# A change to a kernel

A Trainium2 kernel in raw Bass. Each change is traced through the code before it is run; then its result is given, and at the end why.

## The inputs

From the reference program:

~~~python
kernel_name = 'mk_dlrm_tower_d1_rec_r8_418a2e'
~~~

The reference program's inputs, by name, type and shape:

~~~text
dense_ctx: float32 [2048, 16]
ids: int32 [2048, 32]
tbl_0: float32 [1000, 16]
tbl_1: float32 [125000, 16]
tbl_2: float32 [12500, 16]
tbl_3: float32 [1000, 16]
tbl_4: float32 [1000, 16]
tbl_5: float32 [1250, 16]
tbl_6: float32 [125000, 16]
tbl_7: float32 [125000, 16]
tbl_8: float32 [12500, 16]
tbl_9: float32 [1000, 16]
tbl_10: float32 [125000, 16]
tbl_11: float32 [12500, 16]
tbl_12: float32 [1250, 16]
tbl_13: float32 [12500, 16]
tbl_14: float32 [1250, 16]
tbl_15: float32 [125000, 16]
tbl_16: float32 [1250, 16]
tbl_17: float32 [12500, 16]
tbl_18: float32 [1000, 16]
tbl_19: float32 [1250, 16]
tbl_20: float32 [1000, 16]
tbl_21: float32 [1000, 16]
tbl_22: float32 [12500, 16]
tbl_23: float32 [125000, 16]
tbl_24: float32 [12500, 16]
tbl_25: float32 [12500, 16]
tbl_26: float32 [125000, 16]
tbl_27: float32 [1000, 16]
tbl_28: float32 [12500, 16]
tbl_29: float32 [1250, 16]
tbl_30: float32 [1000, 16]
tbl_31: float32 [1250, 16]
W_top1: float32 [208, 512]
b_top1: float32 [512]
W_top2: float32 [512, 256]
b_top2: float32 [256]
W_top3: float32 [256, 1]
L0_rec_W0: float32 [32, 32, 64]
L0_rec_W1: float32 [32, 64, 64]
L0_rec_W2: float32 [32, 64, 64]
~~~

## The kernel

This version passes the check below. Lines that stand in the diff are not repeated here, as marked.

~~~python
from contextlib import ExitStack
import concourse.bass as bass
from concourse import mybir
import numpy as np
ALU = mybir.AluOpType
# ... lines 6 to 12 stand in the diff
DIM = 16
K = 64
BATCH = 2048
TILES = BATCH // P
SD = DIM // 2
COLS = SD * P
BLK = COLS // 2
SHIFTS = P // FIELDS
# ... lines 21 to 27 stand in the diff
POOL_CHUNKS = tuple(c for c in range(C1) if c % 4 == 3)
DVE_L = C1 - len(POOL_CHUNKS)
DVE_STEP = 2 * DVE_L + C0
# ... lines 31 to 46 stand in the diff
    return DVE_L + C0 * prepare + c - c // 4
def pool_index(layer, c):
    return c // 4 + (len(POOL_CHUNKS) if layer == L2 else 0)
def dve_before(s):
    return C0 + DVE_STEP * s
def first_layer_from(s, first):
    return 0 if first else dve_before(s - 1) + DVE_L
def last_in_buffer(i, ring, per_step):
    return i - ring if i >= ring else i + ring * ((per_step - 1 - i) // ring) - per_step
# ... lines 56 to 62 stand in the diff
        def psum(name, shape, dt=F32):
# ... lines 64 to 79 stand in the diff
        p_pool = sb("p_pool", [P, POOL_RING, COLS])
# ... lines 81 to 87 stand in the diff
        w0_s = sb("w0_s", [P, C0, K])
        w0_lb = sb("w0_lb", [HALF, K])
        w1_s = sb("w1_s", [P, C1, K])
        w2_s = sb("w2_s", [P, C1, K])
        wt1 = sb("wt1", [P, 3, H1])
        wt1_d = sb("wt1_d", [P, H1])
        wt2 = sb("wt2", [P, H1 // P, H2])
# ... lines 95 to 106 stand in the diff
        lo_gathered = sem("lo_gathered")
# ... lines 108 to 133 stand in the diff
            (w1_s[:], w1.rearrange("(c p) k -> p c k", p=P)),
            (w2_s[:], w2.rearrange("(c p) k -> p c k", p=P)),
            (wt2[:], w_top2.rearrange("(c p) n -> p c n", p=P)),
            (wt3[:], w_top3), (bt1[:], b_top1), (bt2[:], b_top2),
        ] + [(wt1[b * K:(b + 1) * K, n, :], w_top1[n * K:(n + 1) * K])
             for n in range(3) for b in range(2)]
        LOADED = 16 * (len(CONSTS) + 1)
        def a_tile(u, layer, n):
            half = C1 // 2
            if (n < half) == (layer == L1):
                return a_high[:, u, n % half, :]
            return a_low[:, n % half, :]
        block = ctx.enter_context(nc.Block())
        @block.sync
        def _(sp):
            for dst, src in CONSTS:
# ... lines 150 to 198 stand in the diff
                ).then_inc(hi_gathered, 16)
            def product(s, u, first, layer, c):
                i = pool_index(layer, c)
                if i == 0:
                    pool.wait_ge(x_ready[0], s + 1)
                if i == len(POOL_CHUNKS):
                    pool.wait_ge(x_ready[1], s + 1)
                if layer == L1:
                    pool.wait_ge(a_loaded[u][c // GROUP], a_loads(s, u))
                if not first or i >= POOL_RING:
                    pool.wait_ge(pool_used, POOL_STEP * s + last_in_buffer(i, POOL_RING, POOL_STEP) + 1)
                x = x1 if layer == L1 else x2
                nc.gpsimd.tensor_tensor(p_pool[:, i % POOL_RING, :], a_tile(u, layer, c), x[:],
                                        ALU.mult).then_inc(pool_made, 1)
            def products(s, u, first, n):
                layer = L1 if n < len(POOL_CHUNKS) else L2
                product(s, u, first, layer, POOL_CHUNKS[n % len(POOL_CHUNKS)])
            def even_step(s, t, first, gather):
                if gather:
                    pool.wait_ge(hi_loaded, 16 * (t + 2))
                for n in range(POOL_STEP):
                    products(s, 0, first, n)
                    if gather:
# ... lines 222 to 234 stand in the diff
                            gather_lo(f)
# ... lines 236 to 251 stand in the diff
                odd_step(2 * t + 1, t, True)
                even_step(2 * t + 2, t + 1, False, True)
            odd_step(2 * TILES - 3, TILES - 2, False)
            even_step(2 * TILES - 2, TILES - 1, False, False)
# ... lines 256 to 273 stand in the diff
                        last = nc.scalar.activation(x[half * K:(half + 1) * K, b * BLK:(b + 1) * BLK],
                                                    acc[n][b * K:(b + 1) * K, :], ACT.Relu)
                last.then_inc(x_ready[n], 1)
            def relu0(s, u, first, before):
                act.wait_ge(dve_used, first_layer_from(s, first) + C0)
                relu_both_halves(x1, 0)
                if u == 0 and not first:
                    act.wait_ge(z_made, 3 * before - 2)
                nc.scalar.activation(out_l[:, 0, u, :], acc[0][:], ACT.Relu).then_inc(relu_done[0], 1)
            def relu1(s, u, before):
                act.wait_ge(dve_used, dve_before(s) + DVE_L)
                act.wait_ge(pool_used, POOL_STEP * s + len(POOL_CHUNKS))
                relu_both_halves(x2, 1)
                if before is not None:
                    act.wait_ge(z_made, 3 * before)
                nc.scalar.activation(out_l[:, 1, u, :], acc[1][:], ACT.Relu).then_inc(relu_done[1], 1)
            def relu2(s, u, prepare, before):
                act.wait_ge(dve_used, dve_before(s) + 2 * DVE_L + C0 * prepare)
                act.wait_ge(pool_used, POOL_STEP * (s + 1))
# ... lines 293 to 346 stand in the diff
        @block.vector
        def _(dve):
            def slot_free(s, i, first):
                if not first or i < C0 or i >= DVE_RING:
                    dve.wait_ge(dve_used, dve_before(s) + last_in_buffer(i, DVE_RING, DVE_STEP) + 1)
            def product(s, u, first, prepare, layer, c):
                i = dve_index(layer, c, prepare)
                slot_free(s, i, first)
                if i == 0:
                    dve.wait_ge(x_ready[0], s + 1)
                if c == 0 and layer == L2:
                    dve.wait_ge(x_ready[1], s + 1)
                if layer == L1 and c % GROUP == 0:
                    dve.wait_ge(a_loaded[u][c // GROUP], a_loads(s, u))
                x = x1 if layer == L1 else x2
                nc.vector.tensor_tensor(p_dve[:, i % DVE_RING, :], a_tile(u, layer, c), x[:],
# ... lines 363 to 401 stand in the diff
                        sums(this, 0)
                if prepare:
                    for c in range(C0):
                        slot_free(s, DVE_L + c, first)
                        first_layer_product(s + 1, False, c, (DVE_L + c) % DVE_RING)
                for c in range(C1):
                    if c in POOL_CHUNKS:
                        continue
                    product(s, u, first, prepare, L2, c)
                    if c == SUM_AFTER and this is not None:
# ... lines 412 to 453 stand in the diff
                                            prod[:, b * BLK:(b + 1) * BLK], start=start, stop=stop)
                return last
            def chunk(s, prepare, layer, c):
                n, w = (1, w1_s[:, (c + C1 // 2) % C1, :]) if layer == L1 else (2, w2_s[:, c, :])
                if c == 0:
                    pe.wait_ge(relu_done[n], s)
                if c in POOL_CHUNKS:
                    i = pool_index(layer, c)
                    pe.wait_ge(pool_made, POOL_STEP * s + i + 1)
                    contract(n, w, p_pool[:, i % POOL_RING, :], c == 0, c == C1 - 1
                             ).then_inc(pool_used, 1)
                else:
                    i = dve_index(layer, c, prepare)
                    pe.wait_ge(dve_made, dve_before(s) + i + 1)
                    contract(n, w, p_dve[:, i % DVE_RING, :], c == 0, c == C1 - 1
                             ).then_inc(dve_used, 1)
            def first_layer_chunk(s, first, c, slot):
                n = P if c < C0 - 1 else HALF
                if c == 0 and not first:
                    pe.wait_ge(relu_done[0], s)
                pe.wait_ge(dve_made, first_layer_from(s, first) + c + 1)
                contract(0, w0_s[0:n, c, :], p_dve[0:n, slot, :], c == 0, c == C0 - 1
                         ).then_inc(dve_used, 1)
            def mlp1(t):
                pe.wait_ge(z_made, 3 * (t + 1))
                pe.wait_ge(dense_loaded, 16 * (t + 1))
# ... lines 480 to 488 stand in the diff
                pe.wait_ge(mlp_done, 3 * t + 1)
# ... lines 490 to 512 stand in the diff
                            mlp2(before)
                if prepare:
                    if before is not None:
                        mlp3(before)
                    for c in range(C0):
# ... lines 518 to 537 stand in the diff
def pairs():
    delta, m = np.divmod(np.arange(FIELDS * HALF), FIELDS)
# ... lines 540 to 550 stand in the diff
    raw = {k: np.asarray(v) for k, v in inputs.items()}
    m, h = pairs()
    w0 = raw["L0_rec_W0"]
    arrays = {"ids": raw["ids"]}
    arrays.update({f"tbl_{f}": raw[f"tbl_{f}"] for f in range(FIELDS)})
    arrays.update(
        dense_t=raw["dense_ctx"].T, w0_mh=w0[m, h], w0_hm=w0[h, m],
        w1=raw["L0_rec_W1"].reshape(FIELDS * K, K), w2=raw["L0_rec_W2"].reshape(FIELDS * K, K),
# ... lines 559 to 565 stand in the diff
    aps = {k[3:]: nc.dram_tensor(k, v.shape, mybir.dt.from_np(v.dtype), kind="ExternalInput").ap()
# ... lines 567 to 573 stand in the diff
~~~

## The check

Each version is built for the chip and then run in the instruction-level simulator with its race detector on. The run must end, and the outputs must be finite and agree with the reference within bounds. A version can fail by a data race, a semaphore race, a deadlock, NaN or inf, wrong values, a read of memory that it has not written, or a refusal by the build. The simulator fills memory that was never written with NaN and refuses most reads of bytes that still belong to an earlier tile. The race detector takes semaphore waits and drains, with what follows from them, as order. Queue order serves between TensorE's matmuls and transposes, except in the row-tile case below; on another engine it does not order a compute instruction's write after an earlier compute instruction's read, whatever the distance. It also counts as data races, when nothing orders them, two engines on one PSUM bank and 32-partition quadrant, reads included; two matmuls from different row tiles of one tiling mode into one bank and quadrant; and two Pool instructions in which different Q7 cores both read or both write the same 16 partitions, the cores being counted from each operand's start partition. A wait on an engine's compute instruction covers its earlier compute instructions. Most reads of SBUF or PSUM bytes last written under another tensor's name are refused, padding included.

## Change 1, to the kernel above

~~~diff
--- before.py
+++ after.py
@@ -6,7 +6,6 @@
 ACT = mybir.ActivationFunctionType
 AX_X = mybir.AxisListType.X
 F32 = mybir.dt.float32
-BF16 = mybir.dt.bfloat16
 I32 = mybir.dt.int32
 P = 128
 FIELDS = 32
@@ -21,7 +20,9 @@
 C0 = 5
 HALF = FIELDS // 2
 C1 = FIELDS * K // P
-SEL = 1 + C0
+TURNS = FIELDS * DIM // P
+X_ROWS = FIELDS + HALF
+QR_LOADS = 2 * SHIFTS + 1
 GROUP = 4
 H1, H2 = 512, 256
 DENSE = 16
@@ -31,16 +32,16 @@
 POOL_STEP = 2 * len(POOL_CHUNKS)
 DVE_RING = 6
 POOL_RING = 3
-ONE_BF16 = np.uint16(0x3F80)
 L1, L2 = "second layer", "third layer"
-TURN_AFTER = (0, 3)
-SPREAD_AFTER = {2: 0, 3: 1, 4: 2, 5: 3, 7: 4, 8: 5}
-R_KEPT = 3
-COPIED = 1 + R_KEPT
+TURN_AFTER = 1
 MLP1_AFTER, MLP2_AFTER = 9, 13
-SUM_AFTER, SPLIT_AFTER = 8, 1
-HI_AFTER = [range(2 * n, 2 * n + 2) for n in range(8)]
-LO_AFTER = [(), (), range(0, 2), range(2, 4), range(4, 7), range(7, 10), range(10, 13), range(13, 16)]
+SUM_AFTER = 8
+LO = 10
+HI = FIELDS - LO
+HI_AFTER = [range(0, 3), range(3, 6), range(6, 9), range(9, 12), range(12, 15), range(15, 18),
+            range(18, 20), range(20, 22)]
+LO_FROM = 3
+LO_AFTER = [()] * LO_FROM + [range(2 * n, 2 * n + 2) for n in range(5)]
 def dve_index(layer, c, prepare):
     if layer == L1:
         return c - c // 4
@@ -56,7 +57,7 @@
 def a_loads(s, u):
     return 16 * (s - u) + 32
 def build_kernel(nc, ids, tables, dense_t, w0_mh, w0_hm, w1, w2, w_top1, b_top1, w_top2, b_top2,
-                 w_top3, sel_r, ident, scratch, y):
+                 w_top3, ident, scratch, y):
     with ExitStack() as ctx:
         def sb(name, shape, dt=F32):
             return ctx.enter_context(nc.sbuf_tensor(name, shape, dt))
@@ -64,16 +65,14 @@
             return ctx.enter_context(nc.psum_tensor(name, shape, dt))
         def sem(name):
             return ctx.enter_context(nc.semaphore(name))
-        ids_lo = sb("ids_lo", [P, HALF], I32)
-        ids_hi = sb("ids_hi", [P, HALF], I32)
+        ids_lo = sb("ids_lo", [P, LO], I32)
+        ids_hi = sb("ids_hi", [P, HI], I32)
         rows = sb("rows", [P, FIELDS * DIM])
-        rest = sb("rest", [P, DIM, FIELDS])
-        parts = sb("parts", [P, DIM, 3, FIELDS], BF16)
-        x_parts = sb("x_parts", [3 * FIELDS, COLS], BF16)
+        x_or_h1 = sb("x_or_h1", [P, H1])
         a_low = sb("a_low", [P, C1 // 2, COLS])
         a_high = sb("a_high", [P, 2, C1 // 2, COLS])
         q_tile = sb("q_tile", [P, COLS])
-        r_tiles = sb("r_tiles", [P, R_KEPT, COLS])
+        r_tiles = sb("r_tiles", [P, C0, COLS])
         x1 = sb("x1", [P, COLS])
         x2 = sb("x2", [P, COLS])
         p_dve = sb("p_dve", [P, DVE_RING, COLS])
@@ -81,7 +80,6 @@
         out_l = sb("out_l", [P, 3, 2, BLK])
         z = sb("z", [P, 3, P])
         dense = sb("dense", [P, P])
-        h1 = sb("h1", [P, H1 // P, P])
         h2 = sb("h2", [P, H2 // P, P])
         y_row = sb("y_row", [1, P])
         w0_b = sb("w0_b", [P, C0 - 1, K])
@@ -95,12 +93,12 @@
         wt3 = sb("wt3", [P, H2 // P])
         bt1 = sb("bt1", [P, H1 // P])
         bt2 = sb("bt2", [P, H2 // P])
-        sel_rs = sb("sel_rs", [3 * FIELDS, SEL, P], BF16)
-        idn = sb("idn", [P, P], BF16)
+        idn = sb("idn", [P, P])
         acc = [psum(f"acc{n}", [P, BLK]) for n in range(3)]
-        spread = psum("spread", [P, 2, COLS])
-        aux = psum("aux", [P, COLS], BF16)
-        aux_f = aux[:].bitcast(F32)
+        turned_x = psum("turned_x", [P, TURNS, P])
+        mlp_acc = psum("mlp_acc", [P, H1])
+        x_tile = x_or_h1[:].rearrange("p (j b) -> p j b", b=P)
+        h1 = x_or_h1[:].rearrange("p (n b) -> p n b", b=P)
         w_loaded = sem("w_loaded")
         lo_loaded = sem("lo_loaded")
         hi_loaded = sem("hi_loaded")
@@ -108,26 +106,24 @@
         hi_gathered = sem("hi_gathered")
         dense_loaded = sem("dense_loaded")
         x_stored = sem("x_stored")
+        qr_loaded = sem("qr_loaded")
         a_loaded = [[sem(f"a_loaded{u}{g}") for g in range(C1 // GROUP)] for u in range(2)]
         y_stored = sem("y_stored")
         w0_ready = sem("w0_ready")
-        split_step = sem("split_step")
         dense_clear = sem("dense_clear")
         dve_made = sem("dve_made")
         z_made = sem("z_made")
         pool_made = sem("pool_made")
         turned = sem("turned")
-        spread_made = sem("spread_made")
         dve_used = sem("dve_used")
         pool_used = sem("pool_used")
         mlp_made = sem("mlp_made")
         x_copied = sem("x_copied")
-        spread_copied = sem("spread_copied")
         relu_done = [sem(f"relu_done{n}") for n in range(3)]
         x_ready = [sem(f"x{n + 1}_ready") for n in range(2)]
         mlp_done = sem("mlp_done")
         CONSTS = [
-            (idn[:], ident.bitcast(BF16)), (sel_rs[:], sel_r.bitcast(BF16)),
+            (idn[:], ident),
             (w0_s[:, 0:C0 - 1, :], w0_mh[0:(C0 - 1) * P].rearrange("(c p) k -> p c k", p=P)),
             (w0_b[:], w0_hm[0:(C0 - 1) * P].rearrange("(c p) k -> p c k", p=P)),
             (w0_s[0:HALF, C0 - 1, :], w0_mh[(C0 - 1) * P:]), (w0_lb[:], w0_hm[(C0 - 1) * P:]),
@@ -150,49 +146,73 @@
                 sp.dma_start(dst, src).then_inc(w_loaded, 16)
             sp.wait_ge(dense_clear, 2)
             sp.dma_start(wt1_d[0:DENSE, :], w_top1[3 * K:]).then_inc(w_loaded, 16)
-            def load_a(u, g):
+            def x0_of(t, u, a, b):
+                return scratch[bass.ds(t, 1), a:b, u * COLS:(u + 1) * COLS].rearrange("t m n -> (t m) n")
+            def load_a(t, u, g):
                 c = (g * GROUP + C1 // 2) % C1
-                x0 = scratch[u].rearrange("(c r) n -> r c n", r=2)
+                x0 = x0_of(t, u, 2 * c, 2 * (c + GROUP)).rearrange("(c r) n -> r c n", r=2)
                 for r in range(2):
                     place = slice(r * K, (r + 1) * K), slice(c % (C1 // 2), c % (C1 // 2) + GROUP)
                     dst = a_low[place[0], place[1], :] if c < C1 // 2 else a_high[place[0], u, place[1], :]
-                    src = x0[r:r + 1, c:c + GROUP, :].broadcast_to([K, GROUP, COLS])
-                    sp.dma_start(dst, src).then_inc(a_loaded[u][g], 16)
-            def step(s, u):
-                sp.wait_ge(spread_copied, COPIED * (s + 1) + 1)
-                sp.dma_start(scratch[1 - u], q_tile[0:FIELDS, :]).then_inc(x_stored, 16)
-                sp.wait_ge(x_stored, 16 * (s + 2))
-                load_a(1 - u, 0)
-                load_a(1 - u, 1)
+                    sp.dma_start(dst, x0[r:r + 1].broadcast_to([K, GROUP, COLS])).then_inc(a_loaded[u][g], 16)
+            def load_qr(t, u):
+                for q in range(SHIFTS):
+                    part = slice(q * FIELDS, (q + 1) * FIELDS)
+                    sp.dma_start(q_tile[part, :], x0_of(t, u, 0, FIELDS)).then_inc(qr_loaded, 16)
+                    first = x0_of(t, u, q, q + 1)
+                    src = bass.AP(first.tensor, first.offset,
+                                  [[DIM * P, FIELDS], [SHIFTS * DIM * P, C0 - 1], [1, COLS]])
+                    sp.dma_start(r_tiles[part, 0:C0 - 1, :], src).then_inc(qr_loaded, 16)
+                sp.dma_start(r_tiles[0:HALF, C0 - 1, :], x0_of(t, u, HALF, FIELDS)).then_inc(qr_loaded, 16)
+            def store_x(t):
+                for first, last in (0, FIELDS), (FIELDS, X_ROWS):
+                    n = (last - first) * DIM // P
+                    dst = scratch[bass.ds(t, 1), first:last, :].rearrange(
+                        "t (j m) (d b) -> (t m d) j b", j=n, b=P)
+                    sp.dma_start(dst, x_tile[:, 0:n, :]).then_inc(x_stored, 16)
+            def step(s, u, t, first=False):
+                after = t + u
+                if u == 1:
+                    sp.wait_ge(x_copied, t + 2)
+                    store_x(after)
+                    sp.wait_ge(x_stored, 32 * (t + 2))
+                elif first:
+                    sp.wait_ge(dve_used, C0)
+                else:
+                    sp.wait_ge(pool_used, POOL_STEP * s)
+                load_qr(after, 1 - u)
+                load_a(after, 1 - u, 0)
+                load_a(after, 1 - u, 1)
                 for g in range(2):
                     sp.wait_ge(pool_used, POOL_STEP * s + pool_index(L2, g * GROUP + GROUP - 1) + 1)
-                    load_a(1 - u, 2 + g)
-            sp.wait_ge(spread_copied, 1)
-            sp.dma_start(scratch[0], q_tile[0:FIELDS, :]).then_inc(x_stored, 16)
-            sp.wait_ge(x_stored, 16)
+                    load_a(after, 1 - u, 2 + g)
+            sp.wait_ge(x_copied, 1)
+            store_x(0)
+            sp.wait_ge(x_stored, 32)
+            load_qr(0, 0)
             for g in range(C1 // GROUP):
-                load_a(0, g)
-            step(0, 0)
+                load_a(0, 0, g)
+            step(0, 0, 0, True)
             with sp.Fori(0, TILES - 1) as t:
-                step(2 * t + 1, 1)
-                step(2 * t + 2, 0)
+                step(2 * t + 1, 1, t)
+                step(2 * t + 2, 0, t + 1)
         @block.gpsimd
         def _(pool):
             def load_lo(t, first=False):
                 if not first:
-                    pool.wait_ge(lo_gathered, 16 * HALF * t)
-                pool.dma_start(ids_lo[:], ids[bass.ds(t * P, P), 0:HALF]).then_inc(lo_loaded, 16)
+                    pool.wait_ge(lo_gathered, 16 * LO * t)
+                pool.dma_start(ids_lo[:], ids[bass.ds(t * P, P), 0:LO]).then_inc(lo_loaded, 16)
             def load_hi(t, first=False):
                 if not first:
-                    pool.wait_ge(hi_gathered, 16 * HALF * t)
-                pool.dma_start(ids_hi[:], ids[bass.ds(t * P, P), HALF:FIELDS]).then_inc(hi_loaded, 16)
+                    pool.wait_ge(hi_gathered, 16 * HI * t)
+                pool.dma_start(ids_hi[:], ids[bass.ds(t * P, P), LO:FIELDS]).then_inc(hi_loaded, 16)
             def gather_lo(f):
                 nc.gpsimd.indirect_dma_start(
                     out=rows[:, f * DIM:(f + 1) * DIM], out_offset=None, in_=tables[f],
                     in_offset=bass.IndirectOffsetOnAxis(ap=ids_lo[:, f:f + 1], axis=0),
                 ).then_inc(lo_gathered, 16)
             def gather_hi(f):
-                m = HALF + f
+                m = LO + f
                 nc.gpsimd.indirect_dma_start(
                     out=rows[:, m * DIM:(m + 1) * DIM], out_offset=None, in_=tables[m],
                     in_offset=bass.IndirectOffsetOnAxis(ap=ids_hi[:, f:f + 1], axis=0),
@@ -222,13 +242,13 @@
                         for f in HI_AFTER[n]:
                             gather_hi(f)
             def odd_step(s, t, gather):
-                if gather:
-                    load_lo(t + 2)
-                    load_hi(t + 2)
                 for n in range(POOL_STEP):
-                    if gather and LO_AFTER[n] and not LO_AFTER[n - 1]:
+                    if gather and n == LO_FROM - 1:
+                        load_lo(t + 2)
+                        load_hi(t + 2)
+                    if gather and n == LO_FROM:
                         pool.wait_ge(lo_loaded, 16 * (t + 3))
-                        pool.wait_ge(split_step, 4 * (t + 2))
+                        pool.wait_ge(turned, t + 2)
                     products(s, 1, False, n)
                     if gather:
                         for f in LO_AFTER[n]:
@@ -236,16 +256,16 @@
             load_lo(0, True)
             load_hi(0, True)
             pool.wait_ge(lo_loaded, 16)
-            for f in range(HALF):
+            for f in range(LO):
                 gather_lo(f)
             pool.wait_ge(hi_loaded, 16)
-            for f in range(HALF):
+            for f in range(HI):
                 gather_hi(f)
             load_lo(1)
             load_hi(1)
             pool.wait_ge(lo_loaded, 32)
-            pool.wait_ge(split_step, 4)
-            for f in range(HALF):
+            pool.wait_ge(turned, 1)
+            for f in range(LO):
                 gather_lo(f)
             even_step(0, 0, True, True)
             with pool.Fori(0, TILES - 2) as t:
@@ -256,18 +276,9 @@
             odd_step(2 * TILES - 1, TILES - 1, False)
         @block.scalar
         def _(act):
-            def copy_x(s, first):
-                act.wait_ge(turned, s + 1)
-                if not first:
-                    act.wait_ge(spread_made, SEL * s)
-                nc.scalar.activation(x_parts[:], aux[0:3 * FIELDS, :], ACT.Copy).then_inc(x_copied, 1)
-            def copy_spread(s, first):
-                for j in range(COPIED):
-                    act.wait_ge(spread_made, SEL * s + j + 1)
-                    if j == 0 and not first:
-                        act.wait_ge(x_stored, 16 * s)
-                    dst = r_tiles[:, j - 1, :] if j > 0 else q_tile[:]
-                    nc.scalar.activation(dst, spread[:, j % 2, :], ACT.Copy).then_inc(spread_copied, 1)
+            def copy_x(t):
+                act.wait_ge(turned, t + 1)
+                nc.scalar.activation(x_tile, turned_x[:], ACT.Copy).then_inc(x_copied, 1)
             def relu_both_halves(x, n):
                 for b in range(2):
                     for half in range(2):
@@ -293,54 +304,52 @@
                 if before is not None:
                     act.wait_ge(z_made, 3 * before)
                 nc.scalar.activation(out_l[:, 2, u, :], acc[2][:], ACT.Relu).then_inc(relu_done[2], 1)
-            def mlp1(t):
+            def mlp1(t, tiles):
                 act.wait_ge(mlp_made, 3 * t + 1)
+                act.wait_ge(x_stored, 32 * tiles)
                 for n in range(H1 // P):
-                    last = nc.scalar.activation(h1[:, n, :], aux_f[:, n * P:(n + 1) * P], ACT.Relu,
+                    last = nc.scalar.activation(h1[:, n, :], mlp_acc[:, n * P:(n + 1) * P], ACT.Relu,
                                                 bias=bt1[:, n:n + 1])
                 last.then_inc(mlp_done, 1)
             def mlp2(t):
                 act.wait_ge(mlp_made, 3 * t + 2)
                 for n in range(H2 // P):
-                    last = nc.scalar.activation(h2[:, n, :], aux_f[:, n * P:(n + 1) * P], ACT.Relu,
+                    last = nc.scalar.activation(h2[:, n, :], mlp_acc[:, n * P:(n + 1) * P], ACT.Relu,
                                                 bias=bt2[:, n:n + 1])
                 last.then_inc(mlp_done, 1)
             def mlp3(t):
                 act.wait_ge(mlp_made, 3 * t + 3)
-                nc.scalar.activation(y_row[:], aux_f[0:1, 0:P], ACT.Copy).then_inc(mlp_done, 1)
+                nc.scalar.activation(y_row[:], mlp_acc[0:1, 0:P], ACT.Copy).then_inc(mlp_done, 1)
                 act.wait_ge(mlp_done, 3 * t + 3)
                 act.dma_start(y[:, bass.ds(t * P, P)], y_row[:]).then_inc(y_stored, 16)
             def load_dense(t):
                 act.dma_start(dense[0:DENSE, :], dense_t[:, bass.ds(t * P, P)]).then_inc(dense_loaded, 16)
-            def step(s, u, prepare, tile_before, sums_of_next):
+            def step(s, u, prepare, tile_before, this):
+                if this is not None and prepare:
+                    copy_x(this + 1)
                 if tile_before is not None:
                     load_dense(tile_before)
+                    mlp1(tile_before, tile_before + 2)
+                    mlp2(tile_before)
+                relu1(s, u, None if tile_before is None else tile_before + 1)
+                if tile_before is not None:
+                    mlp3(tile_before)
                 if prepare:
-                    copy_x(s + 1, False)
-                    copy_spread(s + 1, False)
-                    if tile_before is not None:
-                        mlp1(tile_before)
-                        mlp2(tile_before)
-                relu1(s, u, None if tile_before is None else tile_before + 1)
-                if prepare:
-                    if tile_before is not None:
-                        mlp3(tile_before)
-                    relu0(s + 1, 1 - u, False, sums_of_next)
+                    relu0(s + 1, 1 - u, False, None if this is None else this + 1)
                 relu2(s, u, prepare, None if tile_before is None else tile_before + 1)
                 if tile_before is not None:
                     act.wait_ge(y_stored, 16 * (tile_before + 1))
             act.wait_ge(w_loaded, LOADED)
             act.wait_ge(dense_clear, 2)
-            copy_x(0, True)
-            copy_spread(0, True)
+            copy_x(0)
             relu0(0, 0, True, None)
             step(0, 0, True, None, None)
             with act.Fori(0, TILES - 1) as t:
-                step(2 * t + 1, 1, True, None, t + 1)
+                step(2 * t + 1, 1, True, None, t)
                 step(2 * t + 2, 0, True, t, None)
             load_dense(TILES - 1)
-            step(2 * TILES - 1, 1, False, None, None)
-            mlp1(TILES - 1)
+            step(2 * TILES - 1, 1, False, None, TILES - 1)
+            mlp1(TILES - 1, TILES)
             mlp2(TILES - 1)
             mlp3(TILES - 1)
             act.wait_ge(y_stored, 16 * TILES)
@@ -363,39 +372,19 @@
                                         ALU.mult).then_inc(dve_made, 1)
             def first_layer_product(s, first, c, slot):
                 n = P if c < C0 - 1 else HALF
-                if c < R_KEPT:
-                    dve.wait_ge(spread_copied, COPIED * s + 2 + c)
-                    r = r_tiles[:, c, :]
-                else:
-                    dve.wait_ge(spread_made, SEL * s + 2 + c)
-                    r = spread[0:n, (1 + c) % 2, :]
-                nc.vector.tensor_tensor(p_dve[0:n, slot, :], r,
-                                        q_tile[0:n, :], ALU.mult).then_inc(dve_made, 1)
-            def split(t, first):
-                dve.wait_ge(lo_gathered, 16 * HALF * (t + 1))
-                dve.wait_ge(hi_gathered, 16 * HALF * (t + 1))
-                if not first:
-                    dve.wait_ge(turned, 2 * t)
-                full = rows[:].rearrange("p (m d) -> p d m", d=DIM)
-                nc.vector.tensor_copy(parts[:, :, 0, :], full).then_inc(split_step, 1)
-                dve.wait_ge(split_step, 4 * t + 1)
-                nc.vector.tensor_tensor(rest[:], full, parts[:, :, 0, :], ALU.subtract).then_inc(split_step, 1)
-                dve.wait_ge(split_step, 4 * t + 2)
-                nc.vector.tensor_copy(parts[:, :, 1, :], rest[:]).then_inc(split_step, 1)
-                dve.wait_ge(split_step, 4 * t + 3)
-                nc.vector.tensor_tensor(parts[:, :, 2, :], rest[:], parts[:, :, 1, :],
-                                        ALU.subtract).then_inc(split_step, 1)
+                if c == 0:
+                    dve.wait_ge(qr_loaded, 16 * QR_LOADS * (s + 1))
+                nc.vector.tensor_tensor(p_dve[0:n, slot, :], r_tiles[0:n, c, :], q_tile[0:n, :],
+                                        ALU.mult).then_inc(dve_made, 1)
             def sums(t, n):
                 dve.wait_ge(relu_done[n], 2 * (t + 1))
                 nc.vector.reduce_sum(z[:, n, :], out_l[:, n, :, :].rearrange("p u (d b) -> p b (u d)", b=P),
                                      AX_X).then_inc(z_made, 1)
-            def step(s, u, first, prepare, this, before, nxt):
+            def step(s, u, first, prepare, this, before):
                 for c in range(C1):
                     if c in POOL_CHUNKS:
                         continue
                     product(s, u, first, prepare, L1, c)
-                    if c == SPLIT_AFTER and nxt is not None:
-                        split(nxt, False)
                     if c == SUM_AFTER and before is not None:
                         sums(before, 2)
                     if c == SUM_AFTER and this is not None:
@@ -412,42 +401,26 @@
                         sums(this, 1)
             nc.vector.memset(dense[:], 0.0).then_inc(dense_clear, 1)
             nc.vector.memset(wt1_d[:], 0.0).then_inc(dense_clear, 1)
-            split(0, True)
             dve.wait_ge(w_loaded, LOADED)
             for part in (w0_s[FIELDS:K, 0, :], w0_b[FIELDS:K, 0, :]), (w0_s[K:, 0, :], w0_b[K:, 0, :]), \
                     (w0_s[:, 1:C0 - 1, :], w0_b[:, 1:, :]), (w0_s[0:HALF, C0 - 1, :], w0_lb[:]):
                 nc.vector.tensor_tensor(part[0], part[0], part[1], ALU.add).then_inc(w0_ready, 1)
             for c in range(C0):
                 first_layer_product(0, True, c, c)
-            step(0, 0, True, True, None, None, None)
+            step(0, 0, True, True, None, None)
             with dve.Fori(0, TILES - 1) as t:
-                step(2 * t + 1, 1, False, True, t, None, t + 1)
-                step(2 * t + 2, 0, False, True, None, t, None)
-            step(2 * TILES - 1, 1, False, False, TILES - 1, None, None)
+                step(2 * t + 1, 1, False, True, t, None)
+                step(2 * t + 2, 0, False, True, None, t)
+            step(2 * TILES - 1, 1, False, False, TILES - 1, None)
             sums(TILES - 1, 2)
         @block.tensor
         def _(pe):
-            def turn(s, u, first):
-                if u == 0:
-                    pe.wait_ge(split_step, 2 * s + 4)
-                if not first:
-                    pe.wait_ge(x_copied, s)
-                for d in range(SD):
-                    last = nc.tensor.transpose(aux[0:3 * FIELDS, d * P:(d + 1) * P],
-                                               parts[:, u * SD + d, :, :].rearrange("p a m -> p (a m)"),
-                                               idn[:])
+            def turn(t):
+                pe.wait_ge(lo_gathered, 16 * LO * (t + 1))
+                pe.wait_ge(hi_gathered, 16 * HI * (t + 1))
+                for j in range(TURNS):
+                    last = nc.tensor.transpose(turned_x[:, j, :], rows[:, j * P:(j + 1) * P], idn[:])
                 last.then_inc(turned, 1)
-            def spread_x(s, j):
-                if j == 0:
-                    pe.wait_ge(x_copied, s + 1)
-                if j >= 2:
-                    pe.wait_ge(spread_copied, COPIED * s + j - 1)
-                for r in range(1 if j == C0 else 2):
-                    for b in range(2):
-                        last = nc.tensor.matmul(spread[r * K:(r + 1) * K, j % 2, b * BLK:(b + 1) * BLK],
-                                                sel_rs[:, j, r * K:(r + 1) * K],
-                                                x_parts[:, b * BLK:(b + 1) * BLK], start=True, stop=True)
-                last.then_inc(spread_made, 1)
             def contract(n, w, prod, start, stop):
                 for b in range(2):
                     last = nc.tensor.matmul(acc[n][b * K:(b + 1) * K, :], w,
@@ -480,9 +453,9 @@
                 for n in range(H1 // P):
                     cols = slice(n * P, (n + 1) * P)
                     for k in range(3):
-                        nc.tensor.matmul(aux_f[:, cols], wt1[:, k, cols], z[:, k, :],
+                        nc.tensor.matmul(mlp_acc[:, cols], wt1[:, k, cols], z[:, k, :],
                                          start=(k == 0), stop=False)
-                    last = nc.tensor.matmul(aux_f[:, cols], wt1_d[:, cols], dense[:],
+                    last = nc.tensor.matmul(mlp_acc[:, cols], wt1_d[:, cols], dense[:],
                                             start=False, stop=True)
                 last.then_inc(mlp_made, 1)
             def mlp2(t):
@@ -490,23 +463,21 @@
                 for n in range(H2 // P):
                     cols = slice(n * P, (n + 1) * P)
                     for k in range(H1 // P):
-                        last = nc.tensor.matmul(aux_f[:, cols], wt2[:, k, cols], h1[:, k, :],
+                        last = nc.tensor.matmul(mlp_acc[:, cols], wt2[:, k, cols], h1[:, k, :],
                                                 start=(k == 0), stop=(k == H1 // P - 1))
                 last.then_inc(mlp_made, 1)
             def mlp3(t):
                 pe.wait_ge(mlp_done, 3 * t + 2)
                 for k in range(H2 // P):
-                    last = nc.tensor.matmul(aux_f[0:1, 0:P], wt3[:, k:k + 1], h2[:, k, :],
+                    last = nc.tensor.matmul(mlp_acc[0:1, 0:P], wt3[:, k:k + 1], h2[:, k, :],
                                             start=(k == 0), stop=(k == H2 // P - 1))
                 last.then_inc(mlp_made, 1)
-            def step(s, u, prepare, before):
+            def step(s, u, prepare, before, this):
                 for c in range(C1):
                     chunk(s, prepare, L1, c)
                     if prepare:
-                        if c == TURN_AFTER[u]:
-                            turn(s + 1, 1 - u, False)
-                        if c - TURN_AFTER[u] in SPREAD_AFTER:
-                            spread_x(s + 1, SPREAD_AFTER[c - TURN_AFTER[u]])
+                        if this is not None and c == TURN_AFTER:
+                            turn(this + 1)
                         if before is not None and c == MLP1_AFTER:
                             mlp1(before)
                         if before is not None and c == MLP2_AFTER:
@@ -518,20 +489,16 @@
                         first_layer_chunk(s + 1, False, c, (DVE_L + c) % DVE_RING)
                 for c in range(C1):
                     chunk(s, prepare, L2, c)
-                if before is not None:
-                    pe.wait_ge(mlp_done, 3 * (before + 1))
             pe.wait_ge(w_loaded, LOADED)
-            turn(0, 0, True)
-            for j in range(SEL):
-                spread_x(0, j)
+            turn(0)
             pe.wait_ge(w0_ready, 4)
             for c in range(C0):
                 first_layer_chunk(0, True, c, c)
-            step(0, 0, True, None)
+            step(0, 0, True, None, None)
             with pe.Fori(0, TILES - 1) as t:
-                step(2 * t + 1, 1, True, None)
-                step(2 * t + 2, 0, True, t)
-            step(2 * TILES - 1, 1, False, None)
+                step(2 * t + 1, 1, True, None, t)
+                step(2 * t + 2, 0, True, t, None)
+            step(2 * TILES - 1, 1, False, None, None)
             mlp1(TILES - 1)
             mlp2(TILES - 1)
             mlp3(TILES - 1)
@@ -540,11 +507,6 @@
     delta = np.concatenate([delta, np.full(HALF, HALF)])
     m = np.concatenate([m, np.arange(HALF)])
     return m, (m + delta) % FIELDS
-def selector():
-    p = np.arange(P)
-    field = [p % FIELDS] + [(p % FIELDS + SHIFTS * c + p // FIELDS) % FIELDS for c in range(C0)]
-    hot = np.tile(np.arange(FIELDS), 3)[:, None] == np.concatenate(field)[None, :]
-    return hot.astype(np.uint16).reshape(3 * FIELDS, SEL, P) * ONE_BF16
 def kernel(**inputs):
     import concourse.bacc as bacc
     from concourse.bass_utils import run_bass_kernel_spmd
@@ -559,7 +521,7 @@
         w_top1=raw["W_top1"], b_top1=raw["b_top1"].reshape(H1 // P, P).T,
         w_top2=raw["W_top2"], b_top2=raw["b_top2"].reshape(H2 // P, P).T,
         w_top3=raw["W_top3"].reshape(H2 // P, P).T,
-        sel_r=selector(), ident=np.eye(P, dtype=np.uint16) * ONE_BF16,
+        ident=np.eye(P, dtype=np.float32),
     )
     arrays = {f"in_{k}": np.ascontiguousarray(v) for k, v in arrays.items()}
     nc = bacc.Bacc("TRN2", target_bir_lowering=False, num_devices=1)
@@ -567,7 +529,7 @@
            for k, v in arrays.items()}
     tables = [aps.pop(f"tbl_{f}") for f in range(FIELDS)]
     y = nc.dram_tensor("y", (1, BATCH), F32, kind="ExternalOutput").ap()
-    scratch = nc.dram_tensor("x0_of_two_steps", (2, FIELDS, COLS), F32, kind="Internal").ap()
+    scratch = nc.dram_tensor("x0_of_tiles", (TILES, X_ROWS, DIM * P), F32, kind="Internal").ap()
     build_kernel(nc, tables=tables, scratch=scratch, y=y, **aps)
     result = run_bass_kernel_spmd(nc, [arrays], core_ids=[0])
     return result.results[0]["y"].reshape(BATCH, 1)
~~~

### Trace

1. The hunks, in order.
 - Constants: BF16 and SEL go; TURNS = 32·16/128 = 4, X_ROWS = 48, QR_LOADS = 2·4+1 = 9, LO = 10 and HI = 22 come in, with new gather schedules.
 - Buffers: `rest`, `parts`, `x_parts`, `h1` go. `x_or_h1` [P,512] appears, with views `x_tile` and `h1`. `r_tiles` grows to five slots. PSUM `spread` and `aux` become `turned_x` [P,4,128] and `mlp_acc` [P,512]. `idn` is fp32.
 - Semaphores: `qr_loaded` comes in; `split_step`, `spread_made`, `spread_copied` go.
 - SP: `load_a`, `load_qr`, `store_x`, `step` on a DRAM scratch of one plane per tile.
 - Pool: the lo/hi split and the wait on `turned`.
 - ACT: `copy_x`, `mlp1` with an `x_stored` wait, reordered `step`.
 - DVE: `first_layer_product` waits on `qr_loaded`; `split` goes.
 - PE: `turn(t)` per tile; the tail wait on `mlp_done` goes.
 - Host: `ident`, scratch shape.

2. Space. PSUM: acc0..2 are [128, BLK] with COLS = 8·128 = 1024 and BLK = 512, one bank each; `turned_x` is 512 fp32, one bank; `mlp_acc` one. Five of eight banks. In SBUF, r_tiles grows 8 KiB, x_or_h1 2 KiB, idn 256 B. Out go rest 2 KiB, parts 3 KiB, x_parts 2 KiB, h1 2 KiB, sel_rs 1.5 KiB. The net is about minus 0.25 KiB, so space does not grow.

3. Shapes of the transpose. `rows[:, j*P:(j+1)*P]` is 128 columns, eight fields of 16 dims. Row p of turned_x[:, j, :] is field 8j+p//16, dim p%16. All operands are fp32, and an fp32 transpose to PSUM keeps its dtype. `store_x` part one: dst [t, 0:32, 2048] viewed as (t m d) j b with n = 4, giving m = 8, d = 16, partition 128. The merge of (m d): m step 2048, d step 128, 2048 = 16·128, so it merges. Part two: rows 32..47, n = 2, x_tile[:, 0:2] is fields 0..15. That copies the first 16 fields as wraparound. Correct.

4. The `load_qr` values. q_tile part q holds fields 0..31. r_tiles part q, slot c, row i has offset (q + i + 4c)·2048, c ≤ 3; the largest is 3+31+12 = 46 < 48. The former selector gave field (p%32 + 4c + p//32)%32, identical. Last slot: rows HALF..FIELDS = 16..31 into partitions 0..15, field p+16. Identical. `first.offset` carries t·plane plus u·COLS, with `t` a loop register; the AP is built from the sliced one's own offset, so a dynamic term travels if offset holds it. Whether the builder accepts this is not printed.

5. `load_a`: `x0_of(t,u,2c,2(c+4))` has 8 rows, rearranged to 4×2 and r picked, giving [1,4,1024] broadcast to [64,4,1024]. Formerly rows (c r) with c:c+4. Equal. 2c runs to 32 at c = 12. In bounds.

6. Is q_tile/r_tiles free when `load_qr` rewrites it? Readers are DVE first-layer products of step s. In SP step(s, u, t), the load is for step s+1, so products for step s must be done. First: `sp.wait_ge(dve_used, C0)`: PE consumed five first-layer products, hence they finished. Closed. For u == 0 otherwise: `pool_used >= POOL_STEP*s`. POOL_STEP = 8; PE's last pool chunk of step s−1 is c = 15 in L2, after the first_layer_chunks of s in PE order (printed: `for c in range(C0): first_layer_chunk(s+1,...)`, then L2). PE waited `dve_made` for all five. Closed. For u == 1: the waits are `x_copied >= t+2` and `x_stored`. For s = 2t+1, copy_x(t+1) sits at the head of ACT step s, after relu2(s−1) on ACT, which waits `dve_used` through all of step s−1, the C0 products included. ACT increments x_copied in order; a wait covers earlier instructions. Closed.

7. The a_tile reuse. load_a groups 0 and 1 write a_low or a_high. With c = (g·4+8)%16, g 0,1 touch c = 8..15, which is a_high[1−u] by `dst` (c ≥ 8). Who reads a_high[u'] last? Per a_tile, (n<8)==(L1) gives high: L1 n<8 and L2 n≥8. Step s−1's L2 c ≥ 8 read a_high[1−u], u' = 1−u. In u == 0 the wait pool_used ≥ 8s means PE consumed chunk 15 of L2 of step s−1, so Pool's reads are done; DVE's last, c = 14, was consumed by PE earlier. Closed. In u == 1, copy_x follows relu2(s−1), which waits `pool_used >= POOL_STEP*((s-1)+1)` and dve_used through the step. Closed. For first, step 1's a_high[1] has never been used. Groups 2,3 write a_low[0..7], read by L1 n≥8 and L2 n<8 of step s. The wait pool_index(L2,3)+1 = 5: PE consumed L2 c = 3, having consumed L2 c 0..2 and all of L1. Closed; g = 1 covers 4..7.

8. Semaphore mixing on `qr_loaded`. Each step posts nine DMAs, 144; DVE waits 16·9·(s+1) at c == 0. Step s+1's loads are issued only after step s's products, so no later increment mixes in. `x_stored`: two DMAs per tile, waits at 32(t+2) totals; SP waits before the next store. a_loaded: two DMAs, 32, per load; the next load of the same group follows consumption. `a_loads(s,u)` = 16(s−u)+32: s = 2,u = 0 gives 64, the second load. Matches.

9. The x_or_h1 hazards. copy_x(this+1) writes x_tile on ACT at step 2t+1. Earlier readers: store_x(t) DMA, and PE's mlp2 reading h1 (wt2 against h1). copy_x(t+1) waits `turned >= t+2`, incremented after PE turn at step 2t+1, which follows PE mlp2(t−1) in step 2t; that closes PE. For store_x(t): at t = 0, x_tile's store 0 was waited by SP (x_stored 32); ACT reaches copy_x(1) via relu0(0), which needs dve_used, DVE on qr_loaded, SP issued that after x_stored. Closed transitively, and likewise later.
 mlp1(t, t+2) writes h1 and waits x_stored 32·(t+2): stores 0..t+1 done. At ACT step 2t+2, tile_before = t, store_x(t+1) was in SP step 2t+1. Closed. Final: mlp1(15,16), 512 total. Closed.

10. The deadlock question with ACT step order at s = 2t+2: mlp1 and mlp2 precede relu1(s). PE mlp1(t) sits after L1 chunk 9, mlp2 after chunk 13, waiting mlp_done from ACT mlp1. ACT mlp1 needs mlp_made only. z_made 3(t+1) comes from DVE sums(before, 2) at c = 8 in L1, which needs relu_done[2] of step 2t+1, done by ACT relu2 earlier. dense is loaded before. Chunks 10..13 of L1 do not need ACT. PE mlp3 waits mlp_done 3t+2. No cycle. At s = 2t+1, copy_x waits turn, which waits PE chunk 1 of L1 and gathers of tile t+1. PE L1 c=0 waits relu_done[1] = s, already posted.

11. Gathers. lo of tile t+1 in odd_step(2t−1,...): `turned >= t+2` for param t, where gathers fill tile t+2; turn(t+1) occurs in PE step 2t+1, the very step. Pool waits at n = 3 (LO_FROM); the Pool needs products n<3 only for ring slots, PE turn after chunk c = 1 precedes pool chunk 3. Fine. hi gathers in even_step(2t+2,t+1) follow on Pool. The DMA's Pool issue follows the wait. ids reload: lo_gathered 160·(t+2) at n = 2, lo gathers of tile t+1 already issued in the previous odd step; hi 352·(t+2), issued in even_step(2t). Counts: HI_AFTER 18+4 = 22; LO_AFTER has 3+5 = 8 entries, 10 fields, none past LO. All indices fit n<8.

12. PSUM: turned_x rewritten by turn(this+1) in PE step 2t+1, while ACT copy_x(t) read it earlier. `turn` has no x_copied wait now. PE step 2t+1 starts with chunk waiting relu_done[1] ≥ 2t+1, from ACT relu1(2t), after copy_x(t) in ACT order. Closed. mlp_acc: mlp1(t) overwrites bits read by ACT mlp3(t−1); PE tail wait gone. The route: ACT mlp3 precedes relu0(s+1) and relu2(s) of step 2t; PE mlp1(t) in step 2t+2 waits relu_done of later steps. Last mlp1(15) waits z_made 48, from DVE sums, after relu_done[2] of step 31. Closed. h2 is rewritten by ACT mlp2(t+1) after mlp_made, PE order. `dense`: load_dense(t) overwrites what PE mlp1(t−1) read; ACT passed mlp_made earlier. Closed.

13. DVE sums and out_l: relu waits on z_made keep the same arguments: formerly sums_of_next = t+1, now this+1 = t+1. `first_layer_product` partition part: n = 16 for c = 4, contract `p_dve[0:n]`. `w0_s[0:HALF, C0 - 1, :]` matches. Precision: fp32 transposes replace three bf16 parts, at least as exact. r_tiles[HALF:, 4] is never read.

14. The forecast weighs these. Every count and reuse traced closes. The riskiest new access is `load_qr` at odd steps, closed by `sp.wait_ge(x_copied, t + 2)` behind ACT's relu2 of the previous step. What remains is the hand-built `bass.AP` with a dynamic offset and the race detector's view of DRAM scratch, whose store is waited before every load. A pass is expected.

Verdict before the run: it passes the check (chance of passing: 77 in 100).

### Result

The version passed the check.

## Why change 1 passed

A near version was refused by the build:

~~~text
AssertionError: matmul: the stationary operand (lhsT) lowers to [[512, 128], [16, 16], [1, 8]], which must be a [K, M] pattern with exactly one free dimension (got 3 dims including the partition dim); slice or rearrange lhsT so its free dims merge (the compiler back end: "RHS AP can only have one free dimension")
  line 528, in kernel: build_kernel(nc, tables=tables, scratch=scratch, y=y, **aps)
  line 409, in build_kernel: @block.tensor
  line 488, in _: turn(0)
  line 417, in turn: last = nc.tensor.transpose(turned_x[:, u, h, :], x0[:, u, h], idn[:])
~~~

From that version to this one (the hunks that bear on the fault; 4 others are left out):

~~~diff
--- before.py
+++ after.py
@@ -95,7 +96,7 @@
         idn = sb("idn", [P, P])
         acc = [psum(f"acc{n}", [P, BLK]) for n in range(3)]
-        turned_x = psum("turned_x", [P, 2, 2, P])
+        turned_x = psum("turned_x", [P, TURNS, P])
         mlp_acc = psum("mlp_acc", [P, H1])
-        x_tile = x_or_h1[:].rearrange("p (u h b) -> p u h b", u=2, h=2)
+        x_tile = x_or_h1[:].rearrange("p (j b) -> p j b", b=P)
         h1 = x_or_h1[:].rearrange("p (n b) -> p n b", b=P)
         w_loaded = sem("w_loaded")
@@ -146,45 +147,51 @@
             sp.wait_ge(dense_clear, 2)
             sp.dma_start(wt1_d[0:DENSE, :], w_top1[3 * K:]).then_inc(w_loaded, 16)
-            def load_a(u, g):
+            def x0_of(t, u, a, b):
+                return scratch[bass.ds(t, 1), a:b, u * COLS:(u + 1) * COLS].rearrange("t m n -> (t m) n")
+            def load_a(t, u, g):
                 c = (g * GROUP + C1 // 2) % C1
-                x0 = scratch[u, 0:FIELDS].rearrange("(c r) n -> r c n", r=2)
+                x0 = x0_of(t, u, 2 * c, 2 * (c + GROUP)).rearrange("(c r) n -> r c n", r=2)
                 for r in range(2):
                     place = slice(r * K, (r + 1) * K), slice(c % (C1 // 2), c % (C1 // 2) + GROUP)
                     dst = a_low[place[0], place[1], :] if c < C1 // 2 else a_high[place[0], u, place[1], :]
-                    src = x0[r:r + 1, c:c + GROUP, :].broadcast_to([K, GROUP, COLS])
-                    sp.dma_start(dst, src).then_inc(a_loaded[u][g], 16)
-            def load_qr(u):
+                    sp.dma_start(dst, x0[r:r + 1].broadcast_to([K, GROUP, COLS])).then_inc(a_loaded[u][g], 16)
+            def load_qr(t, u):
                 for q in range(SHIFTS):
                     part = slice(q * FIELDS, (q + 1) * FIELDS)
-                    sp.dma_start(q_tile[part, :], scratch[u, 0:FIELDS]).then_inc(qr_loaded, 16)
-                    first = scratch[u, q:q + 1]
+                    sp.dma_start(q_tile[part, :], x0_of(t, u, 0, FIELDS)).then_inc(qr_loaded, 16)
+                    first = x0_of(t, u, q, q + 1)
                     src = bass.AP(first.tensor, first.offset,
-                                  [[COLS, FIELDS], [SHIFTS * COLS, C0 - 1], [1, COLS]])
+                                  [[DIM * P, FIELDS], [SHIFTS * DIM * P, C0 - 1], [1, COLS]])
                     sp.dma_start(r_tiles[part, 0:C0 - 1, :], src).then_inc(qr_loaded, 16)
-                sp.dma_start(r_tiles[0:HALF, C0 - 1, :], scratch[u, HALF:FIELDS]).then_inc(qr_loaded, 16)
-            def store_x(u):
-                dst = scratch[u].rearrange("(h m) (d b) -> (m d) h b", m=HALF, b=P)
-                sp.dma_start(dst[:, 0:2, :], x_tile[:, u, :, :]).then_inc(x_stored, 16)
-                sp.dma_start(dst[:, 2, :], x_tile[:, u, 0, :]).then_inc(x_stored, 16)
-            def step(s, u, t):
+                sp.dma_start(r_tiles[0:HALF, C0 - 1, :], x0_of(t, u, HALF, FIELDS)).then_inc(qr_loaded, 16)
+            def store_x(t):
+                for first, last in (0, FIELDS), (FIELDS, X_ROWS):
+                    n = (last - first) * DIM // P
+                    dst = scratch[bass.ds(t, 1), first:last, :].rearrange(
+                        "t (j m) (d b) -> (t m d) j b", j=n, b=P)
+                    sp.dma_start(dst, x_tile[:, 0:n, :]).then_inc(x_stored, 16)
+            def step(s, u, t, first=False):
+                after = t + u
                 if u == 1:
                     sp.wait_ge(x_copied, t + 2)
-                elif t is not None:
+                    store_x(after)
+                    sp.wait_ge(x_stored, 32 * (t + 2))
+                elif first:
+                    sp.wait_ge(dve_used, C0)
+                else:
                     sp.wait_ge(pool_used, POOL_STEP * s)
-                store_x(1 - u)
-                sp.wait_ge(x_stored, 32 * (s + 2))
-                load_qr(1 - u)
-                load_a(1 - u, 0)
-                load_a(1 - u, 1)
+                load_qr(after, 1 - u)
+                load_a(after, 1 - u, 0)
+                load_a(after, 1 - u, 1)
                 for g in range(2):
                     sp.wait_ge(pool_used, POOL_STEP * s + pool_index(L2, g * GROUP + GROUP - 1) + 1)
-                    load_a(1 - u, 2 + g)
+                    load_a(after, 1 - u, 2 + g)
             sp.wait_ge(x_copied, 1)
             store_x(0)
             sp.wait_ge(x_stored, 32)
-            load_qr(0)
+            load_qr(0, 0)
             for g in range(C1 // GROUP):
-                load_a(0, g)
-            step(0, 0, None)
+                load_a(0, 0, g)
+            step(0, 0, 0, True)
             with sp.Fori(0, TILES - 1) as t:
                 step(2 * t + 1, 1, t)
@@ -412,8 +419,6 @@
                 pe.wait_ge(lo_gathered, 16 * LO * (t + 1))
                 pe.wait_ge(hi_gathered, 16 * HI * (t + 1))
-                x0 = rows[:].rearrange("b (h m u d) -> b u h m d", h=2, m=HALF, u=2)
-                for u in range(2):
-                    for h in range(2):
-                        last = nc.tensor.transpose(turned_x[:, u, h, :], x0[:, u, h], idn[:])
+                for j in range(TURNS):
+                    last = nc.tensor.transpose(turned_x[:, j, :], rows[:, j * P:(j + 1) * P], idn[:])
                 last.then_inc(turned, 1)
             def contract(n, w, prod, start, stop):
@@ -525,5 +530,5 @@
     tables = [aps.pop(f"tbl_{f}") for f in range(FIELDS)]
     y = nc.dram_tensor("y", (1, BATCH), F32, kind="ExternalOutput").ap()
-    scratch = nc.dram_tensor("x0_of_two_steps", (2, X_ROWS, COLS), F32, kind="Internal").ap()
+    scratch = nc.dram_tensor("x0_of_tiles", (TILES, X_ROWS, DIM * P), F32, kind="Internal").ap()
     build_kernel(nc, tables=tables, scratch=scratch, y=y, **aps)
     result = run_bass_kernel_spmd(nc, [arrays], core_ids=[0])
~~~

The easiest place to break was the transpose that replaces the bf16 split. The near version took its operand from `rows[:].rearrange("b (h m u d) -> b u h m d", h=2, m=HALF, u=2)`; `x0[:, u, h]` then picks 8 of each field's 16 dims for 16 fields. That lowers to `[[512, 128], [16, 16], [1, 8]]`: runs of 8 at step 16, which cannot merge, so two free dims remain. The rule comes from the message: lhsT must be "a [K, M] pattern with exactly one free dimension". The build refused it at `turn(0)`.

Here `rows[:, j * P:(j + 1) * P]` is 128 adjacent columns, one free dimension, holding fields 8j to 8j+7 with all 16 dims.

The price is that a transpose now carries both halves of the dims. So `scratch` becomes `(TILES, X_ROWS, DIM * P)`, `store_x` writes a whole tile once, and `x0_of` selects the half by `u * COLS:(u + 1) * COLS`. Partition p of block j is field 8j + p//16, dim p%16, which `"t (j m) (d b) -> (t m d) j b"` sends to its place.

Reuse of `q_tile` and `r_tiles` stays ordered by `x_copied`, `dve_used` or `pool_used` before each `load_qr`.

On a chip. No chip run of this version is shown, and a pass in the simulator leaves that open.

The trace in hindsight. The forecast was right. Step 3 holds the deciding line, 128 adjacent columns per transpose, though it tested dtype and index mapping and never the one-free-dimension rule. Steps 6, 7 and 9 close the buffer reuse.

Step 10 is false in "ACT mlp1 needs mlp_made only": the printed `mlp1` also has `act.wait_ge(x_stored, 32 * tiles)`, as step 9 says. SP's store in step 2t+1 brings that count and waits only on `copy_x(t+1)`, which ACT issues a step earlier, so there is still no cycle. Step 5 slips in "2c runs to 32 at c = 12": 2c is 24 there, and it is the slice's end, `2 * (c + GROUP)`, that is 32.

Step 6 rests partly on the ACT order around `copy_x`, which is printed. The result settles step 4's doubt: the builder accepts `first.offset` with a loop register, and the values agree.

To carry over. When a change makes a slice of a larger tile the stationary operand of a matmul or transpose, write out its [step, count] pairs and check that the free dims merge into one; then check that the store layout follows the new column order.
